# A change to a kernel

A Trainium2 kernel in Tile for eight cores. Each change is traced through the code before it is run; then its result is given, and at the end why.

## The inputs

From the reference program:

~~~python
kernel_name = 'mk_adj_preln_d1_adj_1024_bb4573'
def setup_float32(seed: int = 0):
    np.random.seed(seed)
    _w = jnp.asarray
    def _rec_inputs():
        import jax
        import jax.numpy as jnp
        _gk = jax.random.key(0)
        x = -0.0002928 + 1 * jax.random.normal(jax.random.fold_in(_gk, 1), (2708, 1024), jnp.float32)
        _a = jax.random.bernoulli(jax.random.fold_in(_gk, 2), 0.0014771, (2708, 2708))
        _af = _a.astype(jnp.float32)
        adj = _af
        return x, adj
    x, adj = _rec_inputs()
    def _L0_gnn_setup():
        import jax, jax.numpy as jnp
        import numpy as np
        import math
        SENT_DIM = 1024
        N_SENT = 4096
        key = jax.random.key(0)
        ks = jax.random.split(key, 8)
        D = SENT_DIM
        s = 1.0 / math.sqrt(D)
        return {'sent_embed': jax.random.normal(ks[0], (N_SENT, D), dtype=jnp.float32), 'adj_tensor': jax.random.randint(ks[1], (N_SENT, N_SENT), 0, 2).astype(jnp.float32), 'W_q': jax.random.uniform(ks[2], (D, D), jnp.float32, -s, s), 'b_q': jax.random.uniform(ks[3], (D,), jnp.float32, -s, s), 'W_k': jax.random.uniform(ks[4], (D, D), jnp.float32, -s, s), 'b_k': jax.random.uniform(ks[5], (D,), jnp.float32, -s, s), 'W_v': jax.random.uniform(ks[6], (D, D), jnp.float32, -s, s), 'b_v': jax.random.uniform(ks[7], (D,), jnp.float32, -s, s)}
    _L0_gnn_all = _L0_gnn_setup()
    _L0_gnn_in = {k: v for k, v in _L0_gnn_all.items() if k in ('W_q', 'b_q', 'W_k', 'b_k', 'W_v', 'b_v', )}
    del _L0_gnn_all
    return {
        "x": x,
        "adj": adj,
        "L0_gnn_W_q": _L0_gnn_in["W_q"],
        "L0_gnn_b_q": _L0_gnn_in["b_q"],
        "L0_gnn_W_k": _L0_gnn_in["W_k"],
        "L0_gnn_b_k": _L0_gnn_in["b_k"],
        "L0_gnn_W_v": _L0_gnn_in["W_v"],
        "L0_gnn_b_v": _L0_gnn_in["b_v"],
    }
def setup_inputs():
    return {k: jnp.asarray(v).astype(jnp.bfloat16) for k, v in setup_float32(0).items()}
~~~

## The kernel

This version passes the check below.

~~~python
import contextlib
import functools
import itertools
import concourse.bass as bass
import concourse.tile as tile
from concourse import mybir
from concourse.masks import make_identity
from concourse.replica_groups import CoreAddress, get_dma_mask_from_physical, logical_to_physical_core_id
BF = mybir.dt.bfloat16
F32 = mybir.dt.float32
ACT = mybir.ActivationFunctionType
ALU = mybir.AluOpType
ENG = mybir.EngineType
AX = mybir.AxisListType
N, D, C = 2708, 1024, 8
MA = 272
WL = 256
OL, OX = WL // 8, 128 - WL // 8
PEN = 10000.0
SC = 1.0 / PEN
NI = 84
NB = 22
R2 = N - 8 * NI
DUP = 2048 - R2
LAST = 8 * NI - 128
VOID = 96
NS = 2048 + 8 * NI
GROUPS = [list(range(8))]
CHUNKS = [(i * 512, 512, i * 512) for i in range(4)] + [
    (2048 + DUP, 6 * NI - DUP, 2048), (2048 + 6 * NI, 2 * NI, R2 + 6 * NI)]
def input_shard_spec():
    return {"L0_gnn_W_q": (None, ("core_a", "core_b")), "L0_gnn_W_k": (None, "hbm")}
def kernel(tc, ins, outs):
    nc = tc.nc
    x, adj, out = ins["x"], ins["adj"], outs[0]
    wq, wk, wv = ins["L0_gnn_W_q"], ins["L0_gnn_W_k"], ins["L0_gnn_W_v"]
    bq, bk, bv = ins["L0_gnn_b_q"], ins["L0_gnn_b_k"], ins["L0_gnn_b_v"]
    with (
        tc.sbuf_pool(name="big", bufs=1) as big,
        tc.sbuf_pool(name="mix", bufs=1) as mix,
        tc.sbuf_pool(name="hpool", bufs=1) as hpool,
        tc.psum_pool(name="pz", bufs=1) as pz,
        tc.psum_pool(name="pa", bufs=1) as pa,
        tc.psum_pool(name="pm", bufs=1) as pm,
    ):
        hT_all = hpool.tile([128, 2, 8, 8, 128], BF, name="hT_all", offset=0)
        hT2_x = hpool.tile([128, 8 * NI + 96, 8], BF, name="hT2_x", offset=32768)
        hT2_all = hT2_x[:, 0:8 * NI].rearrange("p (r f) c -> p r f c", r=8)
        V_all = big.tile([128, 2, 8, D], BF, name="V_all")
        V2_all = big.tile([128, 8, 6, 128], BF, name="V2_all")
        V2_own = big.tile([128, 6, 128], BF, name="V2_own")
        WvO = big.tile([128, 8, 128], BF, name="WvO")
        bvo = big.tile([128, 128], BF, name="bvo")
        GT = big.tile([128, 8, 2, 128], BF, name="GT")
        GT2 = big.tile([128, 8, NI], BF, name="GT2")
        adjT = big.tile([128, NB, NI], BF, name="adjT")
        adj_i = big.tile([NI, N], BF, name="adji")
        adj_t = [big.tile([128, N], BF, name="adj0"), None]
        x_t = [big.tile([128, D], BF, name=f"x{t}") for t in range(2)]
        x_i = big.tile([NI, D], BF, name="xi")
        r_t = big.tile([128, 4], F32, name="r_t")
        rbc = big.tile([128, NI], F32, name="rbc")
        ident = big.tile([128, 128], BF, name="ident")
        identf = big.tile([128, 128], F32, name="identf")
        ones = big.tile([128, 128], BF, name="ones")
        eps = big.tile([128, 1], F32, name="eps")
        bqk = big.tile([16, 128], BF, name="bqk")
        bT = big.tile([128, 16], BF, name="bT")
        prod = big.tile([128, 8], F32, name="prod")
        cc = big.tile([128, 1], F32, name="cc")
        chl = big.tile([128, 2], BF, name="chl")
        onesf = big.tile([128, 1], F32, name="onesf")
        sq0 = big.tile([128, 1], F32, name="sq0")
        uw = big.tile([128, 1], F32, name="uw")
        ru = big.tile([128, 4], F32, name="ru")
        dru = big.tile([128, NI], F32, name="dru")
        w32 = big.tile([128, 8], F32, name="w32")
        w32s = big.tile([128, 8], F32, name="w32s")
        early_cm = tc.sbuf_pool(name="early", bufs=1)
        early = early_cm.__enter__()
        M_a = early.tile([128, 8, MA], BF, name="M_a")
        M_b = early.tile([128, 8, 512], BF, name="M_b")
        M_c = early.tile([128, 8, 256], BF, name="M_c")
        WvT = early.tile([128, 8, WL], BF, name="WvT")
        WvX = early.tile([128, 8, 8, OX], BF, name="WvX")
        wvx_own = early.tile([128, 8, OX], BF, name="wvx_own")
        wv_t = [mix.tile([128, D], BF, name=f"wv{e}", offset=2048 * e) for e in range(2)]
        wv_s = early.tile([OX, D], BF, name="wvs")
        bvb = early.tile([128, D], BF, name="bvb")
        hT = [early.tile([128, 8, 128], BF, name=f"hT{t}") for t in range(2)]
        hT_i = early.tile([128, NI, 8], BF, name="hTi")
        wk_t = early.tile([128, 8, 512], BF, name="wk")
        wq_t = early.tile([128, 8, 256], BF, name="wq")
        own_a = early.tile([128, MA], BF, name="own_a")
        own_c = early.tile([128, 256], BF, name="own_c")
        own_b = early.tile([128, 512], BF, name="own_b")
        u_all = early.tile([128, 8, 128], BF, name="u_all")
        own_u = early.tile([128, 128], BF, name="own_u")
        hu = early.tile([128, D], BF, name="hu")
        turn = itertools.count()
        def bank():
            return pz.tile([128, 512], F32, name=f"zp{next(turn) % 5}")
        def bank16():
            return bank()[:].bitcast(BF)
        make_identity(nc, ident[:])
        nc.vector.memset(ones[:], 1.0)
        nc.vector.memset(eps[:], 1e-5)
        nc.vector.memset(onesf[:], 1.0)
        wqr, wkr = wq.rearrange("(k p) m -> p k m", p=128), wk.rearrange("(k p) m -> p k m", p=128)
        def load_wk(k, n=2):
            nc.sync.dma_start(out=wk_t[:, k:k + n], in_=wkr[:, k:k + n])
        def load_wq(k):
            nc.sync.dma_start(out=wq_t[:, k:k + 4], in_=wqr[:, k:k + 4])
        nc.scalar.dma_start(out=bqk[8:16], in_=bk.rearrange("(k p) -> k p", p=128))
        load_wq(0)
        load_wk(0)
        nc.scalar.dma_start(out=bqk[0:8], in_=bq.rearrange("(k p) -> k p", p=128))
        load_wk(2)
        load_wq(4)
        pid = nc.sync.partition_id()
        nc.sync.dma_start(out=x_t[0][:], in_=x[bass.ds(pid * 128, 128), :])
        load_wk(4, 1)
        load_wk(5, 1)
        load_wk(6)
        nc.sync.dma_start(out=x_t[1][:], in_=x[bass.ds(pid * 128 + 1024, 128), :])
        for e in range(2):
            nc.sync.dma_start(out=wv_t[e][:], in_=wv[e * 128:(e + 1) * 128, :])
        nc.sync.dma_start(out=wv_s[:], in_=wv[bass.ds(pid * OX + WL, OX), :])
        nc.sync.dma_start(out=x_i[:], in_=x[bass.ds(pid * NI + R2, NI), :])
        gpid = nc.gpsimd.partition_id()
        gr2i = gpid * NI + R2
        nc.vector.memset(own_a[:], 0.0)
        with contextlib.ExitStack() as stack:
            stack.enter_context(tc.manual_schedule(engines={ENG.PE, ENG.DVE, ENG.Activation, ENG.Pool}))
            shared = [hT_all[:], hT2_all[:], M_a[:], M_c[:], M_b[:], u_all[:], WvX[:]]
            colv_scope = stack.enter_context(contextlib.ExitStack())
            with contextlib.ExitStack() as col_scope:
                col = col_scope.enter_context(tc.collective(replica_groups=GROUPS, shared_outs=shared, sems=8))
                s_h, s_m, s_w = col.sems[0:3], col.sems[3:7], col.sems[7]
                xn, mvs = {}, {}
                sts = {}
                def half_stats(src, n, tag, i):
                    if i == 0:
                        sts[tag] = early.tile([128, 2, 6], F32, name="st" + tag)
                    nc.vector.bn_stats(out=sts[tag][0:n, i, :], in_=src[:, i * 512:(i + 1) * 512])
                def aggregate(n, tag):
                    mvs[tag] = early.tile([128, 2], F32, name="mv" + tag)
                    nc.vector.bn_aggr(out=mvs[tag][0:n], in_=sts[tag][0:n].rearrange("p a b -> p (a b)"))
                def stats(src, n, tag):
                    half_stats(src, n, tag, 0)
                    half_stats(src, n, tag, 1)
                    aggregate(n, tag)
                sds = {}
                def deviation(n, tag):
                    sds[tag] = early.tile([128, 1], F32, name="sd" + tag)
                    nc.scalar.activation(sds[tag][0:n], mvs[tag][0:n, 1:2], ACT.Sqrt, bias=eps[0:n])
                def normalize(src, n, tag):
                    mv = mvs[tag]
                    if tag not in sds:
                        deviation(n, tag)
                    sd = sds[tag]
                    xn[tag] = early.tile([128, D], BF, name="rows", bufs=3)
                    nc.vector.reciprocal(sd[0:n], sd[0:n])
                    nc.vector.tensor_scalar(xn[tag][0:n], src, mv[0:n, 0:1], sd[0:n], ALU.subtract, ALU.mult)
                def h_T(n, tag):
                    tp = bank16().rearrange("p (k f) -> p k f", f=128)
                    for k in range(8):
                        nc.tensor.transpose(tp[:, k, 0:n], xn[tag][0:n, k * 128:(k + 1) * 128], ident[0:n, 0:n])
                    return tp
                def h_keep(dst, n, tp):
                    nc.vector.tensor_relu(dst[:], tp[:, :, 0:n])
                def wv_T(e, between=None):
                    tp = bank16().rearrange("p (k f) -> p k f", f=128)
                    for k in range(8):
                        nc.tensor.transpose(tp[:, k, :], wv_t[e][:, k * 128:(k + 1) * 128], ident[:])
                    es = slice(e * 128, (e + 1) * 128)
                    if between is None:
                        nc.scalar.copy(WvT[:, :, es], tp[:])
                        return
                    nc.scalar.copy(WvT[:, 0:4, es], tp[:, 0:4])
                    between()
                    nc.scalar.copy(WvT[:, 4:8, es], tp[:, 4:8])
                def send_h(t):
                    if t == 2:
                        col.remote_dma_broadcast_einops(
                            hT2_all[:].rearrange("p r f c -> p r (f c)"), hT_i[:].rearrange("p f c -> p (f c)"),
                            remote_sem=s_h[t], repeat="R p f -> S p R f")
                        return
                    col.remote_dma_broadcast_einops(
                        hT_all[:, t].rearrange("p r c f -> p r (c f)"),
                        hT[t][:].rearrange("p c f -> p (c f)"),
                        remote_sem=s_h[t], repeat="R p f -> S p R f")
                V_own = [early.tile([128, D], BF, name=f"vown{t}") for t in range(2)]
                def v_part(t, hf):
                    vp = bank()
                    for k in range(8):
                        nc.tensor.matmul(vp[:, 0:4 * OX], hT[t][:, k, :], WvX[:, 4 * hf:4 * hf + 4, k, :],
                                         start=(k == 0), stop=(k == 7))
                    return vp
                def v_keep(t, c0, c1, r0, r1, vp):
                    n = (r1 - r0) * (c1 - c0)
                    b0 = r0 * OL if c0 == 0 else WL + r0 * OX
                    nc.vector.tensor_tensor(
                        V_own[t][:].rearrange("p (r c) -> p r c", c=128)[:, r0:r1, c0:c1],
                        vp[:, 0:n].rearrange("p (r c) -> p r c", c=c1 - c0),
                        bvb[:, b0:b0 + n].rearrange("p (r c) -> p r c", c=c1 - c0), ALU.add)
                def send_v(t):
                    colv.remote_dma_broadcast_einops(
                        V_all[:, t], V_own[t][:], remote_sem=colv.sems[t], repeat="R p f -> S p R f")
                def warm(n):
                    wp = pm.tile([128, 512], F32, name="misc")
                    for i in range(n):
                        nc.tensor.matmul(wp[:, 0:512], ones[:], ones[:].unsqueeze(1).to_broadcast([128, 4, 128]),
                                         start=True, stop=True)
                nc.scalar.activation(sq0[:], eps[:], ACT.Sqrt)
                warm(8)
                ppid = nc.tensor.partition_id()
                w_col = nc.tensor.snap(ppid // 2 * 128, min_val=0, max_val=384)
                u_col = nc.tensor.snap(ppid % 2 * 128, min_val=0, max_val=128)
                mp = [pa.tile([128, 512], F32, name=f"av{hf}") for hf in range(2)]
                up = pm.tile([128, 512], F32, name="misc")
                def m_part(k):
                    for q in range(2):
                        lhsT = wq_t[:, k, q * 128:(q + 1) * 128]
                        nc.tensor.matmul(mp[q][:], lhsT, wk_t[:, k, :], start=(k == 0), stop=(k == 7))
                def bias():
                    bp = bank16()
                    nc.tensor.transpose(bp[:, 0:16], bqk[:], ident[0:16, 0:16])
                    nc.vector.tensor_copy(bT[:], bp[:, 0:16])
                def uw_part(k):
                    nc.tensor.matmul(up[:, k:k + 1], wk_t[:, k, bass.ds(w_col, 128)], bT[:, k:k + 1],
                                     start=True, stop=True)
                for k in range(3):
                    m_part(k)
                bias()
                m_part(3)
                for k in range(4):
                    uw_part(k)
                for k in range(4, 8):
                    m_part(k)
                for k in range(4, 8):
                    uw_part(k)
                stats(x_t[0][:], 128, "0")
                normalize(x_t[0][:], 128, "0")
                half_stats(x_t[1][:], 128, "1", 0)
                nc.vector.tensor_reduce(uw[:], up[:, 0:8], AX.X, ALU.add)
                nc.vector.tensor_copy(own_a[:, 2:3], uw[:])
                nc.vector.tensor_tensor(own_a[:, 3:4], uw[:], own_a[:, 2:3], ALU.subtract)
                for dst, c0, n in ((own_a[:, 16:MA], 0, 128), (own_c[:], 128, 128), (own_b[:], 256, 256)):
                    for q in range(2):
                        nc.scalar.copy(dst[:, q * n:(q + 1) * n], mp[q][:, c0:c0 + n])
                half_stats(x_t[1][:], 128, "1", 1)
                aggregate(128, "1")
                col.remote_dma_broadcast_einops(M_a[:], own_a[:], remote_sem=s_m[0], repeat="R p f -> S p R f")
                col.remote_dma_broadcast_einops(M_c[:], own_c[:], remote_sem=s_m[1], repeat="R p f -> S p R f")
                col.remote_dma_broadcast_einops(M_b[:], own_b[:], remote_sem=s_m[2], repeat="R p f -> S p R f")
                nc.gpsimd.dma_start(out=bvb[:], in_=bv[:].partition_broadcast(128))
                t0 = h_T(128, "0")
                nc.scalar.activation(hT[0][:, 0:4], t0[:, 0:4], ACT.Relu)
                nc.vector.tensor_relu(hT[0][:, 4:8], t0[:, 4:8])
                wv_T(0, lambda: deviation(128, "1"))
                normalize(x_t[1][:], 128, "1")
                wv_T(1)
                v00, v10 = (pa.tile([128, 512], F32, name=f"av{i}") for i in range(2))
                def v_local(t, vp, c0, c1):
                    for k in range(8):
                        nc.tensor.matmul(vp[:, c0:c1], hT[t][:, k, :], WvT[:, k, c0:c1], start=(k == 0), stop=(k == 7))
                tp = bank16().rearrange("p (k f) -> p k f", f=128)
                for k in range(8):
                    nc.tensor.transpose(tp[:, k, 0:OX], wv_s[:, k * 128:(k + 1) * 128], ident[0:OX, 0:OX])
                nc.scalar.copy(wvx_own[:], tp[:, :, 0:OX])
                ur = bank()
                for k in range(8):
                    nc.tensor.matmul(ur[:, 0:128], bT[:, 8 + k:9 + k].to_broadcast([128, 128]),
                                     wq_t[:, k, bass.ds(u_col, 128)], start=(k == 0), stop=(k == 7))
                v_local(0, v00, 0, 128)
                t1 = h_T(128, "1")
                for ks in (slice(0, 4), slice(4, 8)):
                    nc.vector.tensor_relu(hT[1][:, ks], t1[:, ks])
                nc.vector.tensor_copy(own_u[:], ur[:, 0:128])
                v_local(0, v00, 128, 256)
                stats(x_i[:], NI, "i")
                normalize(x_i[:], NI, "i")
                col.remote_dma_broadcast_einops(
                    WvX[:].rearrange("p r k e -> p r (k e)"), wvx_own[:].rearrange("p k e -> p (k e)"),
                    remote_sem=s_w, repeat="R p f -> S p R f")
                col.remote_dma_broadcast_einops(u_all[:], own_u[:], remote_sem=s_m[3], repeat="R p f -> S p R f")
                send_h(0)
                nc.gpsimd.dma_start(out=adj_t[0][:], in_=adj[bass.ds(gpid * 128, 128), :])
                send_h(1)
                v_local(1, v10, 0, 256)
                for i, M in enumerate((M_a, M_c, M_b)):
                    col.wait_inc(s_m[i], 16, acquire=[M[:]])
                nc.vector.tensor_tensor(w32[:].rearrange("p (h m) -> p m h", h=2),
                                        M_a[:, :, 2].rearrange("p (m h) -> p m h", h=2),
                                        M_a[:, :, 3].rearrange("p (m h) -> p m h", h=2), ALU.add)
                nc.vector.tensor_scalar(w32s[:], w32[:], SC / 32, None, ALU.mult)
                nc.vector.tensor_scalar(w32[:], w32[:], 1.0 / 32, None, ALU.mult)
                nc.vector.tensor_tensor_reduce(
                    prod[:], bT[:, 0:8], bT[:, 8:16], 1.0, 0.0, ALU.mult, ALU.add, accum_out=cc[:])
                nc.vector.tensor_copy(chl[:, 0:1], cc[:])
                nc.vector.tensor_tensor(chl[:, 1:2], cc[:], chl[:, 0:1], ALU.subtract)
                nc.vector.tensor_copy(identf[:], ident[:])
                def M_lhsT(k, m):
                    src, q, j = (k // 2) * 2 + m // 4, k % 2, m % 4
                    if j < 2:
                        return (M_a[:, src, 16:MA], M_c[:, src])[j][:, q * 128:(q + 1) * 128]
                    return M_b[:, src, q * 256 + (j - 2) * 128:q * 256 + (j - 1) * 128]
                for i, m in enumerate((0, 4, 1, 5, 2, 3, 6, 7)):
                    if i == 4:
                        tp_i = h_T(NI, "i")
                        nc.vector.tensor_relu(hT_i[:].rearrange("p f c -> p c f"), tp_i[:, :, 0:NI])
                        send_h(2)
                        nc.gpsimd.dma_start(out=adj_i[:], in_=adj[bass.ds(gr2i, NI), :])
                        adj_t[1] = mix.tile([128, N], BF, name="adj1", offset=0)
                        nc.gpsimd.dma_start(out=adj_t[1][:], in_=adj[bass.ds(gpid * 128 + 1024, 128), :])
                        nc.gpsimd.tensor_copy(WvO[:, :, 0:OL], WvT[:, :, bass.ds(gpid * OL, OL)])
                        nc.gpsimd.tensor_copy(WvO[:, :, OL:128], wvx_own[:])
                        nc.gpsimd.tensor_copy(bvo[:, 0:OL], bvb[:, bass.ds(gpid * OL, OL)])
                        nc.gpsimd.tensor_copy(bvo[:, OL:128], bvb[:, bass.ds(gpid * OX + WL, OX)])
                        col.wait_inc(s_m[3], 16, acquire=[u_all[:]])
                        col.wait_inc(s_w, 16, acquire=[WvX[:]])
                        for t in range(2):
                            col.wait_inc(s_h[t], 16, acquire=[hT_all[:, t]])
                        col.wait_inc(s_h[2], 16, acquire=[hT2_all[:]])
                        col_scope.close()
                        colv = colv_scope.enter_context(tc.collective(
                            replica_groups=GROUPS, shared_outs=[V_all[:], V2_all[:]], sems=3))
                        v_keep(0, 0, OL, 0, 8, v00)
                        v_keep(1, 0, OL, 0, 8, v10)
                        for t, (tag, n) in enumerate((("0", 128), ("1", 128), ("i", NI))):
                            nc.vector.scalar_tensor_tensor(
                                hu[0:n], xn[tag][0:n], 0.0, u_all[0:n].rearrange("p r c -> p (r c)"), ALU.max, ALU.mult,
                                accum_out=ru[0:n, t:t + 1])
                        nc.vector.tensor_scalar(dru[0:NI], identf[0:NI, 0:NI], ru[0:NI, 2:3], None, ALU.mult)
                    gp = bank()
                    for t in range(2):
                        for k in range(8):
                            nc.tensor.matmul(gp[:, t * 128:t * 128 + 128], M_lhsT(k, m), hT[t][:, k, :],
                                             start=(k == 0), stop=(k == 7))
                    nc.scalar.activation(GT[:, m].rearrange("p t f -> p (t f)"), gp[:, 0:256], ACT.Identity,
                                         bias=w32[:, m:m + 1], scale=1.0 / 32)
                    if i == 1:
                        nc.scalar.activation(sq0[:], eps[:], ACT.Exp)
                for g in range(2):
                    gp = bank()
                    for i in range(4):
                        m = g * 4 + i
                        for k in range(8):
                            nc.tensor.matmul(gp[:, i * NI:(i + 1) * NI], M_lhsT(k, m), hT_i[:, :, k],
                                             start=(k == 0), stop=(k == 7))
                    for i in range(4):
                        m = g * 4 + i
                        nc.vector.tensor_scalar(GT2[:, m], gp[:, i * NI:(i + 1) * NI], SC / 32, w32s[:, m:m + 1],
                                                ALU.mult, ALU.add)
                vp = [[v_part(t, hf) for hf in range(2)] for t in range(2)]
                cp = bank()
                for i in range(2):
                    nc.tensor.matmul(cp[:, 0:1], ones[:], chl[:, i:i + 1], start=(i == 0), stop=(i == 1))
                nc.vector.tensor_copy(cc[:], cp[:, 0:1])
                nc.tensor.matmul(cp[:, 128:128 + NI], onesf[0:NI].to_broadcast([NI, 128]), dru[0:NI], start=True, stop=True)
                nc.vector.tensor_scalar(r_t[:, 0:2], ru[:, 0:2], cc[:], 1.0 / 32, ALU.add, ALU.mult)
                nc.vector.tensor_scalar(rbc[:], cp[:, 128:128 + NI], cc[:], SC / 32, ALU.add, ALU.mult)
                for t in range(2):
                    for hf in range(2):
                        v_keep(t, OL, 128, 4 * hf, 4 * hf + 4, vp[t][hf])
                    send_v(t)
            def key_cols(rows, b, c0):
                if b < 16:
                    return rows[:, b * 128:(b + 1) * 128]
                if b == 21 and rows.shape[1] == NS + 96:
                    return rows[:, NS - 32:NS + 96]
                c0 += min((b - 16) * 128, LAST)
                return rows[:, c0:c0 + 128]
            def key_hT(b, k):
                if b < 16:
                    return hT_all[:, b // 8, b % 8, k, :]
                j = min((b - 16) * 128, LAST)
                return hT2_all[:].rearrange("p r f c -> p (r f) c")[:, j:j + 128, k]
            def adj_T(g):
                tp = bank16()
                for i in range(11):
                    b = g * 11 + i
                    nc.tensor.transpose(tp[:, i * NI:(i + 1) * NI], key_cols(adj_i, b, R2), ident[0:NI, 0:NI])
                nc.scalar.copy(adjT[:, g * 11:g * 11 + 11].rearrange("p b i -> p (b i)"), tp[:, 0:11 * NI])
            early_cm.__exit__(None, None, None)
            with tc.sbuf_pool(name="late", bufs=2, reuse_waits="tile") as late:
                state = {}
                class scores:
                    def __init__(self, t):
                        self.t = t
                        self.s = late.tile([128, NS], F32, name="s")
                        self.P = late.tile([128, NS + 96], BF, name=f"P{t}", bufs=1)
                        nc.gpsimd.memset(self.s[:, 2048:2048 + DUP], -1.0e30)
                        self.mx = late.tile([128, 8], F32, name="mx")
                    def chunk(self, ci):
                        t, s, mx = self.t, self.s, self.mx
                        j0, n, key0 = CHUNKS[ci]
                        zp = bank() if (t, ci) != (1, 5) else pa.tile([128, 512], F32, name="av1")
                        if ci < 4:
                            segs = [(0, 512, hT_all[:, ci // 2, ci % 2 * 4:ci % 2 * 4 + 4])]
                        else:
                            r0 = key0 - R2
                            segs = [(0, n, hT2_all[:].rearrange("p r f c -> p c (r f)")[:, :, r0:r0 + n].unsqueeze(1))]
                        for o, w, src in segs:
                            for k in range(8):
                                nc.tensor.matmul(zp[:, o:o + w], GT[:, k, t, :], src[:, :, k, :],
                                                 start=(k == 0), stop=(k == 7))
                        sl = s[:, j0:j0 + n]
                        pen = late.tile([128, 512], BF, name="pen", bufs=3)
                        return [
                            lambda: nc.vector.scalar_tensor_tensor(
                                sl, zp[:, 0:n], r_t[:, t:t + 1], adj_t[t][:, key0:key0 + n], ALU.add, ALU.mult),
                            lambda: nc.vector.tensor_scalar(pen[:, 0:n], sl, 0.0, -PEN, ALU.is_equal, ALU.mult),
                            lambda: nc.vector.tensor_tensor_reduce(
                                sl, sl, pen[:, 0:n], 1.0, -3.0e38, ALU.add, ALU.max, accum_out=mx[:, ci:ci + 1])]
                    def top(self):
                        self.nm = late.tile([128, 1], F32, name="nm")
                        nc.vector.tensor_reduce(self.nm[:], self.mx[:, 0:6], AX.X, ALU.max, negate=True)
                    def exp(self):
                        sm = late.tile([128, 1], F32, name="sm")
                        nc.scalar.activation(self.P[:, 0:NS], self.s[:], ACT.Exp, bias=self.nm[:], accum_out=sm[:])
                        self.sm = sm
                    def invert(self):
                        self.rs = late.tile([128, 1], F32, name="rs")
                        nc.vector.reciprocal(self.rs[:], self.sm[:])
                        nc.vector.tensor_scalar(self.P[:, 0:NS], self.P[:, 0:NS], self.rs[:], None, ALU.mult)
                        nc.scalar.copy(self.P[:, NS:NS + 96].rearrange("p (g j) -> p g j", j=32),
                                       self.P[:, NS - 32:NS].unsqueeze(1).to_broadcast([128, 3, 32]))
                eT = late.tile([128, NB, NI], F32, name="eT", bufs=1)
                PT2 = late.tile([128, NB, NI], BF, name="PT2", bufs=1)
                m1 = late.tile([128, NI], F32, name="m1", bufs=1)
                m4 = late.tile([128, 4, NI], F32, name="m4", bufs=1)
                SMALL = [(0, 6), (6, 6), (12, 6), (18, 4)]
                def small_part(p):
                    b0, nb = SMALL[p]
                    return eT[:, b0:b0 + nb]
                def key_hT2(b, k):
                    if b < 16:
                        return key_hT(b, k)
                    j = min((b - 16) * 128, LAST)
                    return hT2_rows[:, k, j:j + 128]
                def small_scores(p):
                    b0, nb = SMALL[p]
                    zp = bank()
                    for i in range(nb):
                        for k in range(8):
                            nc.tensor.matmul(zp[:, i * NI:(i + 1) * NI], key_hT2(b0 + i, k), GT2[:, k, :],
                                             start=(k == 0), stop=(k == 7))
                    sl = small_part(p)
                    zs = zp[:, 0:nb * NI].rearrange("p (b i) -> p b i", i=NI)
                    row = rbc[:].unsqueeze(1).to_broadcast([128, nb, NI])
                    if p == 0:
                        nc.vector.tensor_tensor(sl, zs, row, ALU.add)
                    else:
                        nc.scalar.copy(sl, zs)
                        nc.gpsimd.tensor_tensor(sl, sl, row, ALU.add)
                def small_mask(p):
                    b0, nb = SMALL[p]
                    sl = small_part(p)
                    nc.vector.tensor_tensor(sl, sl, adjT[:, b0:b0 + nb], ALU.mult)
                def small_pen(p):
                    sl = small_part(p)
                    nc.vector.scalar_tensor_tensor(sl, sl, 0.0, sl, ALU.is_equal, ALU.subtract)
                    if p == 2:
                        nc.vector.memset(eT[0:DUP, 16], 1.0e30)
                    elif p == 3:
                        nc.vector.memset(eT[0:VOID, 21], 1.0e30)
                def small_min(p):
                    b0, nb = SMALL[p]
                    nc.vector.tensor_reduce(m4[:, p], eT[:, b0:b0 + nb].rearrange("p b i -> p i b"), AX.X, ALU.min)
                def small_max():
                    mt = pm.tile([128, 512], F32, name="misc")
                    nc.tensor.transpose(mt[0:NI, 0:128], m1[:], identf[:])
                    nm = late.tile([NI, 1], BF, name="nm2", bufs=1)
                    nc.vector.tensor_reduce(nm[:], mt[0:NI, 0:128], AX.X, ALU.min)
                    dg = late.tile([NI, NI], BF, name="dg", bufs=1)
                    nc.vector.tensor_scalar(dg[:], ident[0:NI, 0:NI], nm[:], None, ALU.mult)
                    return dg
                def small_shift(dg):
                    mb = pm.tile([128, 512], F32, name="misc")
                    nc.tensor.matmul(mb[:, 0:NI], ones[0:NI, :], dg[:], start=True, stop=True)
                    mbs = late.tile([128, NI], F32, name="mbs", bufs=1)
                    nc.scalar.copy(mbs[:], mb[:, 0:NI])
                    nc.gpsimd.tensor_tensor(eT[:], eT[:], mbs[:].unsqueeze(1).to_broadcast([128, NB, NI]), ALU.subtract)
                def small_exp():
                    nc.scalar.activation(PT2[:], eT[:], ACT.Exp, scale=-PEN)
                def small_sum():
                    nc.vector.tensor_reduce(m1[:], PT2[:].rearrange("p b i -> p i b"), AX.X, ALU.add)
                def value_block(b, r):
                    if b < 16:
                        return V_all[:, b // 8, b % 8, r * 128:(r + 1) * 128]
                    return V2_all[:, r, b - 16]
                def value_columns(b, c0, n, ps=slice(0, 128)):
                    if c0 < WL:
                        rs, cs = slice(c0 // OL, (c0 + n) // OL), slice(0, OL)
                    else:
                        rs, cs = slice((c0 - WL) // OX, (c0 - WL + n) // OX), slice(OL, 128)
                    if b < 16:
                        return V_all[:, b // 8, b % 8].rearrange("p (r c) -> p r c", c=128)[:, rs, cs]
                    return V2_all[ps, rs, b - 16, cs]
                def transposed(sc, g):
                    if g == 0:
                        sc.PT = late.tile([128, NB, 128], BF, name="PT")
                    nb = 8 if g < 2 else 6
                    tp = bank16().rearrange("p (k f) -> p k f", f=128)
                    for i in range(nb):
                        b = g * 8 + i
                        nc.tensor.transpose(tp[:, i, :], key_cols(sc.P, b, 2048), ident[:])
                    if g < 2:
                        nc.scalar.copy(sc.PT[:, g * 8:g * 8 + 8], tp[:])
                    else:
                        nc.vector.tensor_copy(sc.PT[:, 16:22], tp[:, 0:6])
                def deliver(col, sems, o, rcv, own, own0, rest, cuts):
                    for arm in tc.SwitchCoreId([ENG.Pool, ENG.SP], n=128):
                        rank = arm.logical % 8
                        root = logical_to_physical_core_id(arm.logical - rank, 0)
                        dst = CoreAddress.from_physical(root)
                        if rank == 0:
                            total = 0
                            for r in range(1, 8):
                                src = logical_to_physical_core_id(arm.logical + r, 0)
                                total += get_dma_mask_from_physical(src, root).bit_count()
                            if sems[0] == 0:
                                col.wait_entry_barrier(synchronizes=[rcv[:]])
                            nc.sync.dma_start(out=own, in_=o[own0:])
                            for sem, (p0, p1) in zip(sems, cuts):
                                col.wait_inc(col.sems[sem], total, acquire=[rcv[p0:p1]])
                                nc.sync.dma_start(out=rest[p0:p1], in_=rcv[p0:p1])
                        else:
                            for sem, (p0, p1) in zip(sems, cuts):
                                col.remote_dma(
                                    rcv[p0:p1, rank - 1], o[p0:p1], remote_sem=col.sems[sem], pid=dst.pnc,
                                    routing_id=dst.rid, dma_engine_mask=get_dma_mask_from_physical(arm.pa.phys, root))
                def weigh(sc, c0, n, aps, start, stop, between={}):
                    w = n // len(aps)
                    for i, ap in enumerate(aps):
                        for b in range(NB - 1):
                            nc.tensor.matmul(ap[:, 0:w], sc.PT[:, b, :], value_columns(b, c0 + i * w, w),
                                             start=(start and b == 0), stop=(stop and b == NB - 2))
                            if b in between:
                                between[b]()
                        if stop:
                            finish(sc, c0, n, aps, i)
                outs_t = {}
                def finish(sc, c0, n, aps, i):
                    t, w = sc.t, n // len(aps)
                    if i == 0:
                        outs_t[t, c0] = late.tile([128, n], BF, name=f"o{t}_{c0}", bufs=1)
                    nc.vector.scalar_tensor_tensor(outs_t[t, c0][:, i * w:(i + 1) * w], aps[i][:, 0:w], 0.0,
                                                   x_t[t][:, c0 + i * w:c0 + (i + 1) * w], ALU.max, ALU.add)
                def send_out(sc, c0, n, rcv, col, sems, cuts=((0, 128),)):
                    r0, sl = 1024 * sc.t, slice(c0, c0 + n)
                    deliver(col, sems, outs_t[sc.t, c0], rcv, out[r0:r0 + 128, sl], 0,
                            out[r0 + 128:r0 + 1024, sl].rearrange("(r p) f -> p r f", p=128), cuts)
                def small_attend(between):
                    oT = late.tile([128, 8, NI], BF, name="oT", bufs=1)
                    small_sum()
                    for hf in range(2):
                        ap = bank()
                        for i in range(4):
                            m = hf * 4 + i
                            for b in range(NB):
                                nc.tensor.matmul(ap[:, i * NI:(i + 1) * NI], value_block(b, m),
                                                 PT2[:, b, :], start=(b == 0), stop=(b == NB - 1))
                            if (hf, i) in between:
                                between[hf, i]()
                        nc.scalar.copy(oT[:, hf * 4:hf * 4 + 4].rearrange("p m i -> p (m i)"), ap[:, 0:4 * NI])
                    sp = pm.tile([128, 512], F32, name="misc")
                    nc.tensor.matmul(sp[0:NI, 0:1], m1[:], onesf[:], start=True, stop=True)
                    rs = late.tile([NI, 1], F32, name="rs2", bufs=1)
                    nc.vector.reciprocal(rs[:], sp[0:NI, 0:1])
                    return rs, oT
                o2 = late.tile([NI, D], BF, name="o2", bufs=1)
                def small_out(rs, oT):
                    tp = pm.tile([128, 512], F32, name="misc")[:].bitcast(BF)
                    for m in range(8):
                        nc.tensor.transpose(tp[0:NI, m * 128:(m + 1) * 128], oT[:, m, :], ident[:])
                    rl = late.tile([NI, D], BF, name="rl2", bufs=1)
                    for sl, cs in ((slice(WL, D), slice(OL, 128)), (slice(0, WL), slice(0, OL))):
                        nc.scalar.activation(rl[:, sl].rearrange("p (r c) -> p r c", r=8),
                                             tp[0:NI].rearrange("p (r c) -> p r c", c=128)[:, :, cs],
                                             ACT.Relu, scale=rs[:])
                        nc.vector.tensor_tensor(o2[:, sl], rl[:, sl], x_i[:, sl], ALU.add)
                def small_send(col, sem, rcv):
                    deliver(col, [sem], o2, rcv, out[2048:R2 + NI, :], DUP,
                            out[R2 + NI:N, :].rearrange("(r p) f -> p r f", p=NI), [(0, NI)])
                def value_hT(j, k):
                    j = min(j * 128, 8 * NI - 32)
                    return hT2_x[:, j:j + 128, k]
                def v2_sums(vp, j0, nj):
                    for j in range(nj):
                        for k in range(8):
                            nc.tensor.matmul(vp[:, j * 128:(j + 1) * 128], value_hT(j0 + j, k), WvO[:, k, :],
                                             start=(k == 0), stop=(k == 7))
                    nc.vector.tensor_tensor(
                        V2_own[:, j0:j0 + nj], vp[:, 0:nj * 128].rearrange("p (j c) -> p j c", c=128),
                        bvo[:].unsqueeze(1).to_broadcast([128, nj, 128]), ALU.add)
                hT2_rows = late.tile([128, 8, 8 * NI], BF, name="hT2_rows", bufs=1)
                sc0 = scores(0)
                for g in range(3):
                    j = 8 * NI + 32 * g
                    nc.scalar.copy(hT2_x[:, j:j + 32], hT2_x[:, 8 * NI - 32:8 * NI])
                for k in range(0, 8, 2):
                    (nc.gpsimd.tensor_copy if k < 4 else nc.scalar.copy)(
                        hT2_rows[:, k:k + 2], hT2_all[:].rearrange("p r f c -> p c (r f)")[:, k:k + 2])
                for ci in range(6):
                    for step in sc0.chunk(ci):
                        step()
                    if ci == 3:
                        v2_sums(bank(), 0, 4)
                        v2_sums(bank(), 4, 2)
                        colv.remote_dma_broadcast_einops(
                            V2_all[:].rearrange("p r j c -> p r (j c)"), V2_own[:].rearrange("p j c -> p (j c)"),
                            remote_sem=colv.sems[2], repeat="R p f -> S p R f")
                        for t in range(2):
                            colv.wait_inc(colv.sems[t], 16, acquire=[V_all[:, t]])
                        colv.wait_inc(colv.sems[2], 16, acquire=[V2_all[:]])
                        colv_scope.close()
                    if ci == 4:
                        adj_T(0)
                sc1 = scores(1)
                adj_T(1)
                sc0.top()
                for p in range(4):
                    small_scores(p)
                    small_mask(p)
                    if p > 0:
                        small_min(p - 1)
                    small_pen(p)
                small_min(3)
                sc0.exp()
                nc.vector.tensor_reduce(m1[:], m4[:].rearrange("p b i -> p i b"), AX.X, ALU.min)
                c = [sc1.chunk(0), sc1.chunk(1)]
                sc0.invert()
                c[0][0]()
                c[1][0]()
                c[0][1]()
                c.append(sc1.chunk(2))
                dg = small_max()
                c[1][1]()
                c[0][2]()
                c[2][0]()
                c[1][2]()
                c.append(sc1.chunk(3))
                transposed(sc0, 0)
                small_shift(dg)
                for i in range(3, 6):
                    if i > 3:
                        c.append(sc1.chunk(i))
                    c[i - 1][1]()
                    c[i][0]()
                    c[i - 1][2]()
                    if i < 5:
                        transposed(sc0, i - 2)
                c[5][1]()
                c[5][2]()
                sc1.top()
                small_exp()
                sc1.exp()
                hw = 4 * OX
                pieces = [(0, WL, hw), (0, WL + hw, hw), (0, 0, WL),
                          (1, WL, 5 * OX), (1, WL + 5 * OX, 3 * OX), (1, 0, WL)]
                offs = [14 * sum(n for _, _, n in pieces[:i]) for i in range(6)]
                rcv = [hpool.tile([128, 7, n], BF, name=f"rcv{i}", offset=offs[i])
                       for i, (_, _, n) in enumerate(pieces)]
                rcv2 = hpool.tile([NI, 7, D], BF, name="rcv_s", offset=28672)
                shared2 = [r[:] for r in rcv] + [rcv2[:]]
                with tc.collective(replica_groups=GROUPS, shared_outs=shared2, sems=8) as col2:
                    def at(i):
                        t, c0, n = pieces[i]
                        return (sc0, sc1)[t], c0, n
                    av = [[pa.tile([128, 512], F32, name=f"av{i}")] for i in range(2)]
                    weigh(*at(0), av[0], True, False)
                    sc1.invert()
                    rs2, oT = small_attend({(1, g): functools.partial(transposed, sc1, g) for g in range(3)})
                    def side_by_side():
                        av.extend([[bank()] for _ in range(3)])
                        av.append([bank(), bank()])
                        for i, g, j in ((0, 0, 0), (1, 1, 0), (2, 2, 0), (3, 3, 0),
                                        (5, 0, 0), (5, 1, 1), (4, 2, 0)):
                            sc, c0, n = at(i)
                            w = n // len(av[i])
                            ps = slice(32 * g, 32 * g + 32)
                            nc.tensor.matmul(av[i][j][:, 0:w], sc.PT[ps, 21, :], value_columns(21, c0 + j * w, w, ps),
                                             start=(i > 1), stop=(i == 0))
                        finish(*at(0), av[0], 0)
                        send_out(*at(0), rcv[0], col2, [0])
                        small_send(col2, 1, rcv2)
                    steps = {1: lambda: small_out(rs2, oT), 4: side_by_side}
                    weigh(*at(1), av[1], True, True, steps)
                    send_out(*at(1), rcv[1], col2, [2])
                    for i in range(2, 5):
                        weigh(*at(i), av[i], False, True)
                        send_out(*at(i), rcv[i], col2, [1 + i])
                    weigh(*at(5), av[5], False, True)
                    send_out(*at(5), rcv[5], col2, [6, 7], ((0, 64), (64, 128)))
~~~

## The check

Each version is built for the chip and then run in the instruction-level simulator with its race detector on. The run must end, and the outputs must be finite and agree with the reference within bounds. A version can fail by a data race, a semaphore race, a deadlock, NaN or inf, wrong values, a read of memory that it has not written, or a refusal by the build. The simulator fills memory that was never written with NaN and refuses most reads of bytes that still belong to an earlier tile. Tile gives a tile its slot at its first write; tiles of one tag take their slots in the order in which the code first writes them, while other ready work may be reordered; a deadlock over slots is found when the kernel is built.

## Change 1, to the kernel above

~~~diff
--- before.py
+++ after.py
@@ -255,6 +255,10 @@
                 col.remote_dma_broadcast_einops(M_c[:], own_c[:], remote_sem=s_m[1], repeat="R p f -> S p R f")
                 col.remote_dma_broadcast_einops(M_b[:], own_b[:], remote_sem=s_m[2], repeat="R p f -> S p R f")
                 nc.gpsimd.dma_start(out=bvb[:], in_=bv[:].partition_broadcast(128))
+                ur = up[:, 128:256]
+                for k in range(8):
+                    nc.tensor.matmul(ur, bT[:, 8 + k:9 + k].to_broadcast([128, 128]),
+                                     wq_t[:, k, bass.ds(u_col, 128)], start=(k == 0), stop=(k == 7))
                 t0 = h_T(128, "0")
                 nc.scalar.activation(hT[0][:, 0:4], t0[:, 0:4], ACT.Relu)
                 nc.vector.tensor_relu(hT[0][:, 4:8], t0[:, 4:8])
@@ -269,15 +273,11 @@
                 for k in range(8):
                     nc.tensor.transpose(tp[:, k, 0:OX], wv_s[:, k * 128:(k + 1) * 128], ident[0:OX, 0:OX])
                 nc.scalar.copy(wvx_own[:], tp[:, :, 0:OX])
-                ur = bank()
-                for k in range(8):
-                    nc.tensor.matmul(ur[:, 0:128], bT[:, 8 + k:9 + k].to_broadcast([128, 128]),
-                                     wq_t[:, k, bass.ds(u_col, 128)], start=(k == 0), stop=(k == 7))
                 v_local(0, v00, 0, 128)
                 t1 = h_T(128, "1")
                 for ks in (slice(0, 4), slice(4, 8)):
                     nc.vector.tensor_relu(hT[1][:, ks], t1[:, ks])
-                nc.vector.tensor_copy(own_u[:], ur[:, 0:128])
+                nc.vector.tensor_copy(own_u[:], ur)
                 v_local(0, v00, 128, 256)
                 stats(x_i[:], NI, "i")
                 normalize(x_i[:], NI, "i")
@@ -286,8 +286,9 @@
                     remote_sem=s_w, repeat="R p f -> S p R f")
                 col.remote_dma_broadcast_einops(u_all[:], own_u[:], remote_sem=s_m[3], repeat="R p f -> S p R f")
                 send_h(0)
-                nc.gpsimd.dma_start(out=adj_t[0][:], in_=adj[bass.ds(gpid * 128, 128), :])
+                nc.gpsimd.dma_start(out=adj_t[0][:, 0:1024], in_=adj[bass.ds(gpid * 128, 128), 0:1024])
                 send_h(1)
+                nc.gpsimd.dma_start(out=adj_t[0][:, 1024:N], in_=adj[bass.ds(gpid * 128, 128), 1024:N])
                 v_local(1, v10, 0, 256)
                 for i, M in enumerate((M_a, M_c, M_b)):
                     col.wait_inc(s_m[i], 16, acquire=[M[:]])
@@ -353,12 +354,14 @@
                         m = g * 4 + i
                         nc.vector.tensor_scalar(GT2[:, m], gp[:, i * NI:(i + 1) * NI], SC / 32, w32s[:, m:m + 1],
                                                 ALU.mult, ALU.add)
-                vp = [[v_part(t, hf) for hf in range(2)] for t in range(2)]
+                vp = [[v_part(0, 0)]]
                 cp = bank()
                 for i in range(2):
                     nc.tensor.matmul(cp[:, 0:1], ones[:], chl[:, i:i + 1], start=(i == 0), stop=(i == 1))
+                nc.tensor.matmul(cp[:, 128:128 + NI], onesf[0:NI].to_broadcast([NI, 128]), dru[0:NI], start=True, stop=True)
                 nc.vector.tensor_copy(cc[:], cp[:, 0:1])
-                nc.tensor.matmul(cp[:, 128:128 + NI], onesf[0:NI].to_broadcast([NI, 128]), dru[0:NI], start=True, stop=True)
+                vp[0].append(v_part(0, 1))
+                vp.append([v_part(1, hf) for hf in range(2)])
                 nc.vector.tensor_scalar(r_t[:, 0:2], ru[:, 0:2], cc[:], 1.0 / 32, ALU.add, ALU.mult)
                 nc.vector.tensor_scalar(rbc[:], cp[:, 128:128 + NI], cc[:], SC / 32, ALU.add, ALU.mult)
                 for t in range(2):
~~~

### Trace

1. The diff in order.
 - Hunk 1: the eight-trip `ur` group is issued before `h_T(128, "0")` and writes `up[:, 128:256]`, in the `pm` tag `misc`. It reads `bT[:, 8:16]` and `wq_t`.
 - Hunk 2: the old `ur = bank()` group goes, so one `bank()` call fewer is made; `own_u` is copied from the slice `ur`.
 - Hunk 3: the `adj_t[0]` load is split at column 1024, with the second part after `send_h(1)`.
 - Hunk 4: `cp` is taken after only one `v_part`, and the `dru` matmul moves ahead of `nc.vector.tensor_copy(cc[:], cp[:, 0:1])`. The other three `v_part` calls follow that copy.

2. Does the new `ur` fit and have legal operands? `up` is `[128, 512]` F32, 2048 bytes, one bank. Columns 128 to 255 are bytes 512 to 1023 of it. The output is fp32 in PSUM, N is 128, and the operands are the same SBUF ones as before. `ur` is already an access pattern, so it is passed as `ur` to both the matmul and `tensor_copy`. This closes.

3. Are the inputs written by then? `bias()` transposes `bqk`, all 16 rows, into `bp[:, 0:16]` and copies them into `bT` after `m_part(2)`. `wq_t[:, k]` for k = 0 to 7 comes from `load_wq(0)` and `load_wq(4)`, and `m_part(0)` to `m_part(7)` have already used every k. `u_col` is snapped before `mp`. Each source has a writer under the same name, traced earlier, so Tile orders it.

4. Does the first `ur` matmul, `start=(k == 0)`, destroy the `uw` products in the same bank? `uw_part(k)` writes column k with `start=True, stop=True`, so columns 0 to 7 are finished single matmuls. The Trainium skill's PSUM page says that a first matmul clears the written bits over the whole bank but not the data. Column 0 thus keeps its value, just as it does when `uw_part(1)` starts. No later matmul accumulates into columns 0 to 7. In the `ur` group itself, k = 0 clears and overwrites columns 128 to 255, k = 3 adds where the bits are set, and k = 7 closes. No other matmul enters this bank in between, so the sum is whole.

5. Can PE write `up[:, 128:256]` while DVE reads `up[:, 0:8]`? The PSUM page makes two engines on one bank and quadrant an error even at different columns. The reader `nc.vector.tensor_reduce(uw[:], up[:, 0:8], AX.X, ALU.add)` is traced before the `ur` matmuls. Tile serializes any same-bank pair of two engines within a tensor, and both are accesses to the tile `up`. PE therefore waits for that reduce. The manual schedule fixes engine order and still leaves semaphores to Tile.

6. Does that new wait close a cycle? Before the reduce DVE runs `stats`, `normalize` for "0" and `half_stats` of `x_t[1]`. These need the x loads and the Sqrt on ACT. None needs `h_T(128, "0")` or anything later on PE. The reduce needs `uw_part(7)`, which is before `ur` on PE. The chain is uw_part, reduce, ur, h_T; no arrow goes back.

7. Who takes `misc` next, with `bufs=1`? The order is `warm`, `up`, then `mt` in `small_max`. The last access to `up` is now the copy into `own_u`, far ahead of `mt`. PE does not ask for `misc` in between: `v00`, `v10` use `pa`, the others use `bank()`. No slot cycle forms.

8. Bank numbers after the removed call: bias 0, h_T "0" 1, wv_T(0) 2, wv_T(1) 3, the `wv_s` transposes 4, then t1 takes zp0 instead of zp1. Is zp0 free? Its earlier tile is `bp`, read by the `bT` copy long before. The loop gives i = 0 zp1 (t0, read by the two Relus), i = 1 zp2 (wv_T(0), read by ACT copies), i = 2 zp3, i = 3 zp4 (read into `wvx_own`). Then `tp_i` takes zp0, whose t1 was read into `hT[1]`. Each reader stands earlier on its engine than anything depending on the new tile.

9. Hunk 4 banks. After `tp_i`, i = 4 to 7 take zp1, zp2, zp3, zp4, and g = 0, 1 take zp0, zp1. Then vp00 takes zp2, `cp` zp3, vp01 zp4, vp10 zp0, vp11 zp1. zp2 to zp4 wait for GT activations on ACT. zp0 and zp1 wait for the `GT2` tensor_scalars on DVE, which stand before the `cc` copy there. Five tiles are live on five tags. The next `bank()` call, `sc0.chunk(0)`, takes zp2, released by `v_keep(0, OL, 128, 0, 4, ...)`; chunk 1 takes zp3 once `rbc` is computed. Both releases lie upstream.

10. Does the moved `dru` matmul harm `cp[:, 0:1]`? The `chl` pair is complete (i = 0 starts, i = 1 stops) before `start=True` on columns 128 to 211. Bits are cleared, column 0 keeps its data, and the `cc` copy reads it afterwards. `dru` was written on DVE in the i == 4 block, before the `GT2` instructions, so PE's wait for it does not rest on the `cc` copy. The rbc line still finds `cc` and `cp[:, 128:212]` in place. The copy now waits for both matmuls, and no PE write of `cp` follows it. Indices `vp[0][0]`, `vp[0][1]`, `vp[1][0]`, `vp[1][1]` all exist for the `v_keep` loop.

11. The tail: `side_by_side` takes five banks in one go. All calls after t1 keep their number and spacing, so each tile still follows the tile five calls before it, and five consecutive calls give five different tags. The changed starting number alters only the labels.

12. Hunk 3: columns 0 to 1023 and 1024 to 2707 cover all 2708, on both sides of the copies, with the same row slice. Chunk 1 reads 512 to 1023, chunk 2 begins at 1024, and chunks 4 and 5 end at 2708. No read goes without a writer, and Tile makes each reader wait for the part it touches. The rows are contiguous runs of 2048 and 3368 bytes, within Pool-queue SWDGE use. `send_h(1)` needs `hT[1]`, which rests on neither part, so placing it between them creates no cycle.

13. The forecast weighs a shared bank for `uw` and `ur`, a moved start flag in `cp`, and a shifted rotation. The riskiest new access is the `ur` write beside the read of `up[:, 0:8]`. It is closed by the reduce being traced first in the same tile, together with finished columns that a start flag does not erase. No step ends in a failure, so a pass is expected.

Verdict before the run: it passes the check (chance of passing: 90 in 100).

### Result

The version passed the check.

## Why change 1 passed

A near version deadlocked:

~~~text
concourse.bass_interp.DeadlockException: Deadlock detected!
Tile zp1_339 (needed by I-340, InstMatmult from kernel.py::168) is waiting for a slot of tag 'zp1' (without tag= or offset=, a tile's tag is its name) of pool 'pz' (bufs=1); all of that tag's slots are held by zp1_273.
If the tiles on a line above must be live at the same time, raise bufs= for their tag or give some of them another tag.
Core 0, ins I-341, InstMatmult from kernel.py::168 deadlocked waiting for instruction I-340, InstMatmult from kernel.py::168 to start in instruction I-341
[cut]
~~~

From that version to this one:

~~~diff
--- before.py
+++ after.py
@@ -256,7 +256,7 @@
                 col.remote_dma_broadcast_einops(M_b[:], own_b[:], remote_sem=s_m[2], repeat="R p f -> S p R f")
                 nc.gpsimd.dma_start(out=bvb[:], in_=bv[:].partition_broadcast(128))
-                ur = bank()
+                ur = up[:, 128:256]
                 for k in range(8):
-                    nc.tensor.matmul(ur[:, 0:128], bT[:, 8 + k:9 + k].to_broadcast([128, 128]),
+                    nc.tensor.matmul(ur, bT[:, 8 + k:9 + k].to_broadcast([128, 128]),
                                      wq_t[:, k, bass.ds(u_col, 128)], start=(k == 0), stop=(k == 7))
                 t0 = h_T(128, "0")
@@ -278,5 +278,5 @@
                 for ks in (slice(0, 4), slice(4, 8)):
                     nc.vector.tensor_relu(hT[1][:, ks], t1[:, ks])
-                nc.vector.tensor_copy(own_u[:], ur[:, 0:128])
+                nc.vector.tensor_copy(own_u[:], ur)
                 v_local(0, v00, 128, 256)
                 stats(x_i[:], NI, "i")
~~~

The easiest break was the bank rotation. Moving the u group ahead of `h_T(128, "0")` makes its tile live across five later `bank()` calls, because its only reader, `nc.vector.tensor_copy(own_u[:], ur)`, stands on DVE after both relus of `t1`.

The near version took `ur = bank()` there. The count then runs `bp` zp0, `ur` zp1, `t0` zp2, `wv_T(0)` zp3, `wv_T(1)` zp4, the `wv_s` transposes zp0, `t1` zp1. `t1` needs the slot `ur` still holds. `ur` is released only by the `own_u` copy, which waits on the in-order DVE behind relus that need `t1`. The message names the tag: `zp1_339` waits and `zp1_273` holds. That these are `t1` and `ur` follows from the count, since the message gives no variable names.

`ur = up[:, 128:256]` takes no `pz` slot, so `t1` falls on zp0, whose `bp` was read into `bT` long before. `up` keeps `misc` until the `own_u` copy, and its next taker is `mt` in `small_max`. The u group's start flag clears written bits over the bank, not data, so columns 0 to 7 survive (skill page on PSUM). In the kernel before the change, `ur` was zp0 and `t1` zp1, after `t0`.

The deciding rule, one slot per name with `bufs=1`, comes from the code and the message.

The trace in hindsight. Steps 7 and 8 decided it: `up` has no `misc` taker until `mt`, and `t1` falls on zp0, whose reader is long past. Their numbers recount correctly, as do those of steps 9, 10 and 12.

Step 11 is false in "keep their number and spacing": the number holds, but `cp` moves from fifth to second among the four `v_part` calls and itself, so `chunk(1)` now follows `cp` on its tag. Step 9 had already traced that correctly.

The trace never named the sharpest danger, the `own_u` copy standing behind the `t1` relus on DVE; step 7 only places that copy ahead of `mt`. The pass settles the doubts over slot cycles and values in the simulator; the chip was not run.

To carry over. When a matmul group moves earlier in a kernel with rotating `bufs=1` PSUM names and a fixed engine order, count the bank calls up to its reader, and check that no tile on the same name must be consumed before that reader on the same engine.
